# A change to a kernel

A Trainium2 kernel in Tile for eight cores. Each change is traced through the code before it is run; then its result is given, and at the end why.

## The inputs

From the reference program:

~~~python
kernel_name = 'mk_cond_resid_d2_seqx_r4_062244'
~~~

The reference program's inputs, by name, type and shape, before any split over the cores:

~~~text
x: bfloat16 [8, 512, 256]
cond_1024: bfloat16 [8, 256]
L0_cond_Wx: bfloat16 [256, 1024]
L0_cond_Wh: bfloat16 [256, 1024]
L0_cond_b: bfloat16 [1024]
L1_cond_w_W: bfloat16 [512, 512]
L1_cond_w_b: bfloat16 [512]
L1_cond_wx_W: bfloat16 [256, 256]
L1_cond_wx_b: bfloat16 [256]
L1_cond_wh_W: bfloat16 [256, 256]
L1_cond_wh_b: bfloat16 [256]
~~~

## The kernel

This version passes the check below.

~~~python
from contextlib import ExitStack
import numpy as np
from concourse import bass, mybir
from concourse.masks import make_identity
BF = mybir.dt.bfloat16
F32 = mybir.dt.float32
I32 = mybir.dt.int32
ACT = mybir.ActivationFunctionType
ALU = mybir.AluOpType
AX = mybir.AxisListType
ET = mybir.EngineType
T, D = 512, 256
L = 8
N = T // L
SWEEPS = 3
G0 = 3
TOL = 2.0 ** -8
GROUPS = [list(range(8))]
def input_shard_spec():
    return {
        "x": (("core_a", "core_b", "hbm"), None, None),
        "cond_1024": (("core_a", "core_b", "hbm"), None),
    }
def kernel(tc, ins, outs):
    nc = tc.nc
    out = outs[0]
    x, cond = ins["x"], ins["cond_1024"]
    with ExitStack() as es:
        pool = es.enter_context(tc.sbuf_pool(name="const", bufs=1))
        sb = es.enter_context(tc.sbuf_pool(name="work", bufs=3))
        ps = es.enter_context(tc.psum_pool(name="ps", bufs=1))
        xt = pool.tile([128, 4, D], BF, name="xt")
        wx0 = pool.tile([128, 2, 1024], BF, name="wx0")
        wh0 = pool.tile([128, 2, 1024], BF, name="wh0")
        w1 = pool.tile([128, 4, 512], BF, name="w1")
        wx1 = pool.tile([128, 2, 256], BF, name="wx1")
        wh1 = pool.tile([128, 2, 256], BF, name="wh1")
        rowsA = pool.tile([128, 128], BF, name="rowsA")
        rowsB = pool.tile([128, 128], BF, name="rowsB")
        ct = pool.tile([128, 2], BF, name="ct")
        idt = pool.tile([128, 128], BF, name="idt")
        warm = pool.tile([128, 1], F32, name="warm")
        zeros = pool.tile([128, 128], BF, name="zeros")
        nc.vector.memset(rowsA[:], 0.0)
        nc.vector.memset(zeros[:], 0.0)
        make_identity(nc, idt[:])
        nc.gpsimd.memset(rowsB[:], 0.0)
        row = lambda a: a.rearrange("(m p) -> m p", p=128)
        with tc.manual_schedule(engines={ET.SP, ET.Activation}):
            def columns(w, n, m, e):
                cols = slice(m * 128, e * 128)
                nc.sync.dma_start(out=w[:, :, cols], in_=ins[n].rearrange("(k p) m -> p k m", p=128)[:, :, cols])
            nc.scalar.activation(warm[:], zeros[:, 0:1], ACT.Sigmoid)
            xj = x[0].rearrange("(p j) d -> p j d", j=4)
            nc.sync.dma_start(out=xt[:, 0:2], in_=xj[:, 0:2])
            columns(wx0, "L0_cond_Wx", 6, 8)
            nc.sync.dma_start(out=rowsA[0:8, :], in_=row(ins["L0_cond_b"]))
            columns(wx0, "L0_cond_Wx", 0, 2)
            columns(wx0, "L0_cond_Wx", 4, 6)
            nc.sync.dma_start(out=xt[:, 2:4], in_=xj[:, 2:4])
            columns(wx0, "L0_cond_Wx", 2, 4)
            for m, e in ((6, 8), (0, 4), (4, 6)):
                columns(wh0, "L0_cond_Wh", m, e)
            nc.sync.dma_start(out=rowsB[0:4, :], in_=row(ins["L1_cond_w_b"]))
            nc.sync.dma_start(out=rowsB[4:6, :], in_=row(ins["L1_cond_wh_b"]))
            nc.sync.dma_start(out=rowsB[6:8, :], in_=row(ins["L1_cond_wx_b"]))
            nc.sync.dma_start(out=w1[:], in_=ins["L1_cond_w_W"].rearrange("(k p) m -> p k m", p=128))
            nc.sync.dma_start(out=wx1[:], in_=ins["L1_cond_wx_W"].rearrange("(k p) m -> p k m", p=128))
            nc.sync.dma_start(out=wh1[:], in_=ins["L1_cond_wh_W"].rearrange("(k p) m -> p k m", p=128))
        with nc.allow_non_contiguous_dma(reason="256 values"):
            nc.gpsimd.dma_start(out=ct[:], in_=cond[0].rearrange("(k p) -> p k", p=128))
        ones = pool.tile([128, 1], BF, name="ones")
        nc.gpsimd.memset(ones[:], 1.0)
        xT = pool.tile([128, 2, L, N], BF, name="xT")
        xW = pool.tile([128, L, 8, N], BF, name="xW")
        ind = pool.tile([128, 8, 128], BF, name="ind")
        HB, GH, CB = ([None] + [pool.tile([128, 2, N + 2], BF, name=f"{n}{p}") for p in range(1, SWEEPS + 1)]
                      for n in ("HB", "GH", "CB"))
        START, END = slice(1, N + 1), slice(2, N + 2)
        PIECES = [(0, 2), (2, 1), (3, 1), (4, 1), (5, 1), (6, 1), (7, 1)]
        Y = [pool.tile([n * N, D], BF, name=f"Y{s}") for s, n in PIECES]
        every = [pool.tile([n * N, 8, D], BF, name=f"every{s}") for s, n in PIECES]
        bA = pool.tile([128, 8], F32, name="bA")
        mx = pool.tile([1, 1], F32, name="mx")
        mxs = pool.tile([1, 8], F32, name="mxs")
        sl = lambda m: slice(m * 128, (m + 1) * 128)
        GATE = {"g": 6, "i": 0, "f": 2, "o": 4}
        def mm(dst, w, rhs):
            nc.tensor.matmul(dst, w, rhs, start=False, stop=True, skip_group_check=True)
        def inject(dst, src, w=None):
            nc.tensor.matmul(dst, idt[:] if w is None else w, src, start=True, stop=False, skip_group_check=True)
        with tc.manual_schedule(engines={ET.PE, ET.Activation, ET.DVE, ET.Pool}):
            nc.vector.tensor_copy(ind[:], idt[:, 0:8].unsqueeze(2).to_broadcast([128, 8, 128]))
            for p in range(1, SWEEPS + 1):
                nc.gpsimd.memset(CB[p][:, :, 1:2], 0.0)
            ys = [pool.tile([128, 2, 2, N], BF, name=f"y{s}") for s, n in PIECES[:-1]]
            lasts = {n: pool.tile([128, 2, 2, N], BF, name=f"last_{n}") for n in ("x2", "zh", "ut")}
            for y in [*ys[1:], *lasts.values()]:
                nc.gpsimd.memset(y[:, :, 1], 0.0)
            wt = ps.tile([128, 128], F32, name="wt", tag="o")
            for i in range(18):
                nc.tensor.matmul(wt[:], zeros[:], zeros[:], start=True, stop=True)
            tps, halves = {}, (slice(0, 2), slice(2, 4))
            def x_turn(i):
                if i == 1:
                    both = ps.tile([128, 2, 2, 128], BF, name="tp1", tag="t")
                for k in range(2):
                    tps[i, k] = both[:, k] if i == 1 else ps.tile([128, 2, 128], BF, name=f"tp0{k}", tag="gi"[k])[:]
                    for j in range(2):
                        nc.tensor.transpose(tps[i, k][:, j], xt[:, 2 * i + j, k * 128:(k + 1) * 128], idt[:])
            def x_copy(i, engines, ks=(0, 1), hss=(0, 1)):
                js = halves[i]
                for hs in hss:
                    for k in ks:
                        eng = nc.vector.tensor_copy if engines[k] == "v" else nc.scalar.copy
                        eng(xT[:, k, hs * 4 + js.start:hs * 4 + js.stop, :],
                            tps[i, k].rearrange("p j (c h) -> p h j c", h=2)[:, hs])
            x_turn(0)
            x_copy(0, "vs")
            blocks = {}
            def x_bias(key, quarter, ms, tag):
                if key not in blocks:
                    blocks[key] = ps.tile([128, 4, 2, N], F32, name="pt", tag=tag), quarter, ms[0]
                pt, _, m0 = blocks[key]
                inject(pt[:, ms[0] - m0:ms[-1] + 1 - m0], ind[:, ms[0]:ms[-1] + 1, :], rowsA[:])
            def x_part(key, quarter, ms, tag, bias=True):
                if bias:
                    x_bias(key, quarter, ms, tag)
                elif key not in blocks:
                    blocks[key] = ps.tile([128, 4, 2, N], F32, name="pt", tag=tag), quarter, ms[0]
                pt, _, m0 = blocks[key]
                st = slice(2 * quarter, 2 * quarter + 2)
                for m in ms:
                    for k in range(2):
                        nc.tensor.matmul(pt[:, m - m0], wx0[:, k, sl(m)], xT[:, k, st, :],
                                         start=(bias is False and k == 0), stop=(k == 1), skip_group_check=True)
            def evac(eng, key, e=slice(0, 2), ms=slice(0, 4)):
                pt, quarter, m0 = blocks[key]
                if isinstance(ms, int):
                    ms = slice(0, ms)
                n = ms.stop - ms.start
                dst = xW[:, 2 * quarter + e.start:2 * quarter + e.stop, m0 + ms.start:m0 + ms.stop, :].rearrange("p s m c -> p m s c")
                src = pt[:, ms, e, :]
                if eng == "b":
                    bias = bA[:, m0 + ms.start:m0 + ms.stop].unsqueeze(2).unsqueeze(3).to_broadcast([128, n, e.stop - e.start, N])
                    nc.vector.tensor_tensor(dst, src, bias, ALU.add)
                elif eng == "sb":
                    for m in range(n):
                        col = m0 + ms.start + m
                        nc.scalar.activation(dst[:, m], src[:, m], ACT.Identity, bias=bA[:, col:col + 1])
                else:
                    (nc.vector.tensor_copy if eng == "v" else nc.scalar.copy)(dst, src)
            E0, E1 = slice(0, 1), slice(1, 2)
            IF, OG = range(0, 4), range(4, 8)
            def beside(tick, place):
                match tick, place:
                    case 0, "c":
                        evac("v", "g", E1, 2)
                        x_copy(1, "vv", [0], [0])
                    case 0, "th":
                        evac("s", "o", E1, 2)
                        evac("s", "if", E1, slice(2, 4))
                    case 0, "h":
                        nc.vector.tensor_copy(bA[:], bt[:])
                        x_copy(1, "vv", [0], [1])
                        x_copy(1, "vv", [1])
                        evac("v", "g", E0, 2)
                    case 1, "so":
                        evac("s", "if", E0)
                    case 1, "pe":
                        x_part("og1", 1, OG, "t", bias=False)
                        x_part("if1", 1, IF, "QP")
                    case 1, "c":
                        evac("b", "og1", E0)
                    case 1, "th":
                        evac("s", "if1", E0, slice(0, 2))
                        evac("s", "if1", E0, slice(2, 4))
                    case 1, "h":
                        evac("v", "o", E0, 2)
                        evac("b", "og1", E1)
                    case 2, "so":
                        evac("s", "if1", E1)
                    case 2, "pe":
                        x_part("if2", 2, IF, "R", bias=False)
                        x_part("og2", 2, OG, "z", bias=False)
                    case 2, "h":
                        evac("b", "if2", E0)
                        evac("b", "og2", E0)
                    case 3, "pe":
                        x_part("og3", 3, OG, "QP", bias=False)
                        x_part("if3", 3, (0, 1), "t")
                    case 3, "c":
                        evac("b", "if2", E1)
                    case 3, "th":
                        evac("sb", "og3", ms=slice(0, 2))
                    case 3, "h":
                        evac("b", "og2", E1)
                        evac("b", "og3", ms=slice(2, 4))
                    case 4, "z":
                        x_part("if3", 3, (2, 3), "t")
                    case 5, "so":
                        evac("s", "if3", E0)
                    case 6, "so":
                        evac("s", "if3", E1)
                        for B in (*HB[1:], *GH[1:]):
                            nc.gpsimd.tensor_copy(B[:, :, 1:2], ct[:].unsqueeze(2))
            def inject_gate(n, s):
                bank = ps.tile([128, 2, N], F32, name=f"p{n}", tag=n)
                inject(bank[:], xW[:, s, GATE[n]:GATE[n] + 2, :])
                return bank
            def inject_r():
                R = ps.tile([128, 2, N], F32, name="R", tag="R")
                inject(R[:], ind[:, 0:2, 0:N], rowsB[:])
                return R
            tile = lambda name: sb.tile([128, 2, N], BF, name=name)
            steps = []
            st = (None, None, None)
            for p in range(SWEEPS):
                if p > 0:
                    st = tuple(B[p][:, :, START] for B in (HB, CB, GH))
                for s in range(L):
                    if s == L - 1:
                        new = tuple(B[p + 1][:, :, END] for B in (HB, CB, GH))
                    else:
                        new = tuple(tile(n)[:] for n in ("hn", "cn", "gn"))
                    if p == 0 and s < G0:
                        new = (new[0], new[1], None)
                    steps.append((s, st, new, p == SWEEPS - 1, p > 0 or s >= G0))
                    st = new
            gap = {i: (B, sb.tile([128, 2, N - 1], BF, name=f"dd{i}"), sb.tile([128, 2, N - 1], BF, name=f"d2{i}"))
                   for i, B in enumerate((HB, CB, GH))}
            def gap_diff(i):
                B, dd, _ = gap[i]
                nc.vector.tensor_tensor(dd[:], B[SWEEPS - 1][:, :, 2:N + 1], B[SWEEPS][:, :, 2:N + 1], ALU.subtract)
            def gap_square(i):
                _, dd, d2 = gap[i]
                nc.vector.tensor_tensor(d2[:], dd[:], dd[:], ALU.mult)
            HELD = len(PIECES) - 3
            def store(eng, q):
                s, n = PIECES[q]
                for e in range(n):
                    eng.dma_start(out=out.rearrange("r (c s) d -> s c r d", s=L)[s + e], in_=every[q][e * N:(e + 1) * N])
            def send(cc, q):
                inc = cc.remote_dma_broadcast_einops(every[q][:], Y[q][:], remote_sem=cc.sems[q], repeat="R p d -> S p R d")
                cc.wait_inc(cc.sems[q], inc, acquire=[every[q][:]])
                if q != HELD:
                    store(nc.sync, q)
            gt0 = {}
            x_bias("g", 0, (6, 7), "QP")
            x_bias("if", 0, (0, 1), "R")
            for key, n, ms, tag in (("g", "g", (6, 7), "QP"), ("if", "i", (0, 1), "R"), ("o", "o", (4, 5), "z")):
                x_part(key, 0, ms, tag, bias=True if n == "o" else None)
                gt0[n] = tile(f"s{n}")
                nc.scalar.activation(gt0[n][:], blocks[key][0][:, 0:2, 0, :], ACT.Tanh if n == "g" else ACT.Sigmoid)
                if n == "i":
                    evac("s", "if", E1, 2)
            x_turn(1)
            bt = ps.tile([128, 8], BF, name="bt", tag="o")
            nc.tensor.transpose(bt[:], rowsA[0:8, :], idt[:8, :8])
            x_part("if", 0, (2, 3), "R")
            nt = len(steps)
            with tc.collective(replica_groups=GROUPS, shared_outs=[e[:] for e in every] + [mxs[:]], sems=len(PIECES) + 1) as cc:
                banks = x2 = pend = R = None
                copies, parts = [], [None, None]
                def product(dst, w, rhs):
                    for m in range(2):
                        for k in range(2):
                            mm(dst[:, m], w(k, m), rhs[:, k])
                RX, RG = (lambda k, m: w1[:, k, sl(m)]), (lambda k, m: w1[:, 2 + k, sl(m)])
                ZX, ZG = (lambda k, m: w1[:, k, sl(2 + m)]), (lambda k, m: w1[:, 2 + k, sl(2 + m)])
                QG, PX = (lambda k, m: wh1[:, k, sl(m)]), (lambda k, m: wx1[:, k, sl(m)])
                def emit_y(s, between=lambda: None):
                    q = next(i for i, (a, n) in enumerate(PIECES) if a + n - 1 == s) if any(a + n - 1 == s for a, n in PIECES) else None
                    if q is None:
                        between()
                        return
                    n = PIECES[q][1]
                    tp = ps.tile([128, D], BF, name="tpo", tag="f" if s == L - 2 else "t")
                    for k in range(2):
                        if k == 1:
                            between()
                        nc.tensor.transpose(tp[:, k * 128:(k + 1) * 128], ys[q][:, k], idt[:])
                    def copy():
                        (nc.vector.tensor_copy if s == L - 2 else nc.scalar.copy)(Y[q][:], tp[0:n * N])
                        send(cc, q)
                    copies.append(copy)
                for tick in range(nt):
                    gru = tick > 0 and steps[tick - 1][4]
                    s, (h, c, _), (hn, cn, _), _, _ = steps[tick]
                    if h is None:
                        gt = gt0
                    else:
                        gt = {}
                        for n in "gifo":
                            if n not in banks:
                                banks[n] = inject_gate(n, s)
                            product(banks[n], lambda k, m: wh0[:, k, sl(GATE[n] + m)], h)
                        for n in "gifo":
                            gt[n] = tile(f"s{n}")
                            nc.scalar.activation(gt[n][:], banks[n][:], ACT.Tanh if n == "g" else ACT.Sigmoid)
                    while copies:
                        copies.pop()()
                    beside(tick, "so")
                    if pend is not None:
                        pend()
                        pend = None
                    beside(tick, "pe")
                    if c is None:
                        nc.vector.tensor_tensor(cn, gt["i"][:], gt["g"][:], ALU.mult)
                    else:
                        t1, t2 = tile("t1"), tile("t2")
                        nc.vector.tensor_tensor(t1[:], gt["i"][:], gt["g"][:], ALU.mult)
                        nc.vector.tensor_tensor(t2[:], gt["f"][:], c, ALU.mult)
                        nc.vector.tensor_tensor(cn, t1[:], t2[:], ALU.add)
                    beside(tick, "c")
                    if gru:
                        s1, (_, _, g), (_, _, gn), emit, _ = steps[tick - 1]
                        if R is None:
                            R = inject_r()
                        product(R, RX, x2)
                        QP = ps.tile([128, 4, N], F32, name="QP", tag="QP")
                        inject(QP[:], ind[:, 4:8, 0:N], rowsB[:])
                        product(QP[:, 2:4], PX, x2)
                        if g is not None:
                            product(R, RG, g)
                            product(QP, QG, g)
                        Z = ps.tile([128, 2, N], F32, name="Z", tag="z")
                        inject(Z[:], ind[:, 2:4, 0:N], rowsB[:])
                        product(Z, ZX, x2)
                        if g is not None:
                            product(Z, ZG, g)
                        beside(tick, "z")
                        rr = tile("rr")
                        nc.scalar.activation(rr[:], R[:], ACT.Sigmoid)
                        R = None
                    th = tile("th")
                    nc.scalar.activation(th[:], cn, ACT.Tanh)
                    beside(tick, "th")
                    if gru:
                        z = tile("z")
                        nc.scalar.activation(z[:], Z[:], ACT.Sigmoid)
                        rq = tile("rq")
                        nc.vector.tensor_tensor(rq[:], rr[:], QP[:, 0:2], ALU.mult)
                    def add_rq():
                        mm(QP[:, 2:4], idt[:], rq[:])
                    if gru and tick == G0 + 1:
                        add_rq()
                    if tick + 1 < nt:
                        banks = {n: inject_gate(n, steps[tick + 1][0]) for n in {0: "gi", 1: "g"}.get(tick, "gifo")}
                    if gru:
                        R = inject_r()
                    if tick > 1 and steps[tick - 2][3]:
                        if tick == nt - 1:
                            add_rq()
                            emit_y(steps[tick - 2][0])
                        else:
                            emit_y(steps[tick - 2][0], add_rq)
                    elif gru and tick != G0 + 1:
                        add_rq()
                    nc.vector.tensor_tensor(hn, gt["o"][:], th[:], ALU.mult)
                    if steps[tick][4]:
                        x2n = tile("x2") if tick + 1 < nt else lasts["x2"][:, :, 0]
                        nc.vector.tensor_tensor(x2n[:, :], xT[:, :, s, :], hn, ALU.add)
                    beside(tick, "h")
                    if gru:
                        tm = tile("tm")
                        nc.scalar.activation(tm[:], QP[:, 2:4], ACT.Tanh)
                        u = tile("u")
                        nc.vector.tensor_scalar(u[:], z[:], -1.0, 1.0, ALU.mult, ALU.add)
                        zh = None
                        if g is not None:
                            zh = tile("zh")
                            nc.vector.tensor_tensor(zh[:], z[:], g, ALU.mult)
                        def pend(u=u, tm=tm, zh=zh, gn=gn, x2=x2, s1=s1, emit=emit):
                            if zh is None:
                                nc.vector.tensor_tensor(gn, u[:], tm[:], ALU.mult)
                                return
                            ut = tile("ut")
                            nc.vector.tensor_tensor(ut[:], u[:], tm[:], ALU.mult)
                            parts[:] = zh, ut
                            nc.vector.tensor_tensor(gn, zh[:], ut[:], ALU.add)
                            if emit:
                                q = [i for i, (a, n) in enumerate(PIECES) if a <= s1][-1]
                                first, n = PIECES[q]
                                (nc.vector if s1 == L - 2 else nc.gpsimd).tensor_tensor(ys[q][:, :, s1 - first], x2[:, :], gn, ALU.add)
                    if steps[tick][4]:
                        x2 = x2n
                while copies:
                    copies.pop()()
                pend()
                _, (_, _, g), (_, _, gn), _, _ = steps[-1]
                product(R, RX, x2)
                P, Q, Z = (ps.tile([128, 2, N], F32, name=n, tag=t) for n, t in (("P", "o"), ("Q", "QP"), ("Z", "z")))
                inject(P[:], ind[:, 6:8, 0:N], rowsB[:])
                product(R, RG, parts[0])
                inject(Q[:], ind[:, 4:6, 0:N], rowsB[:])
                product(R, RG, parts[1])
                rr, z, rq, tm, u = (tile(n) for n in ("rr", "z", "rq", "tm", "u"))
                nc.scalar.activation(rr[:], R[:], ACT.Sigmoid)
                product(P, PX, x2)
                product(Q, QG, g)
                inject(Z[:], ind[:, 2:4, 0:N], rowsB[:])
                product(Z, ZX, x2)
                product(Z, ZG, g)
                nc.scalar.activation(z[:], Z[:], ACT.Sigmoid)
                gap_diff(0)
                gap_diff(1)
                nc.vector.tensor_tensor(rq[:], rr[:], Q[:], ALU.mult)
                emit_y(L - 2)
                yt = [ps.tile([128, 128], F32, name=f"yt{k}", tag="gi"[k]) for k in range(2)]
                for k in range(2):
                    nc.tensor.matmul(yt[k][:], lasts["x2"][:, k], idt[:], start=True, stop=False, skip_group_check=True)
                mm(P[:], idt[:], rq[:])
                nc.scalar.activation(tm[:], P[:], ACT.Tanh)
                gap_square(0)
                copies.pop()()
                nc.vector.tensor_scalar(u[:], z[:], -1.0, 1.0, ALU.mult, ALU.add)
                zh, ut = (lasts[n][:, :, 0] for n in ("zh", "ut"))
                nc.vector.tensor_tensor(zh, z[:], g, ALU.mult)
                for k in range(2):
                    mm(yt[k][:], lasts["zh"][:, k], idt[:])
                nc.vector.tensor_tensor(ut, u[:], tm[:], ALU.mult)
                for k in range(2):
                    mm(yt[k][:], lasts["ut"][:, k], idt[:])
                nc.vector.tensor_tensor(gn, zh, ut, ALU.add)
                nc.scalar.copy(Y[-1][:, 0:128], yt[0][0:N])
                store(nc.scalar, HELD)
                nc.vector.tensor_copy(Y[-1][:, 128:], yt[1][0:N])
                send(cc, len(PIECES) - 1)
                gap_diff(2)
                gap_square(1)
                gap_square(2)
                sums = ps.tile([1, 3, N - 1], F32, name="sums", tag="t")
                for i in range(3):
                    for k in range(2):
                        nc.tensor.matmul(sums[:, i], ones[:], gap[i][2][:, k], start=(k == 0), stop=(k == 1), skip_group_check=True)
                nc.vector.tensor_reduce(mx[:], sums[:], AX.XY, ALU.max)
                inc = cc.remote_dma_broadcast_einops(mxs[:], mx[:], remote_sem=cc.sems[-1], repeat="R p f -> S p (R f)")
                cc.wait_inc(cc.sems[-1], inc, acquire=[mxs[:]])
            top = pool.tile([1, 1], F32, name="top")
            nc.vector.tensor_reduce(top[:], mxs[:], AX.X, ALU.max)
            v = nc.values_load(top[0:1, 0:1].bitcast(I32), min_val=0, max_val=2 ** 31 - 1)
            with tc.If(v > int(np.float32(D * TOL ** 2).view(np.int32)), preferred_fallthrough_block=False):
                xo = pool.tile([128, 2, T], BF, name="xo")
                wo = pool.tile([128, 8, T], BF, name="wo")
                yo = pool.tile([128, 2, T], BF, name="yo")
                nc.vector.tensor_copy(xo[:].rearrange("p k (c s) -> p k s c", s=L), xT[:])
                for m in range(8):
                    nc.vector.tensor_copy(wo[:, m].rearrange("p (c s) -> p s c", s=L), xW[:, :, m])
                one = lambda name, n=2: pool.tile([128, n, 1], BF, name=name)
                h, c, g = one("h1"), one("c1"), one("g1")
                nc.vector.tensor_copy(h[:], HB[1][:, :, 1:2])
                nc.vector.tensor_copy(g[:], HB[1][:, :, 1:2])
                nc.vector.memset(c[:], 0.0)
                xi, wi, gs, gg, t1, t2, th, x2, fu, rq, tm, dl, yi = (
                    one(f"o{i}", n) for i, n in enumerate((2, 8, 6, 2, 2, 2, 2, 2, 4, 2, 2, 2, 2)))
                with tc.For_i(0, T, 1) as i:
                    nc.vector.tensor_copy(xi[:], xo[:, :, bass.ds(i, 1)])
                    nc.vector.tensor_copy(wi[:], wo[:, :, bass.ds(i, 1)])
                    A = ps.tile([128, 8, 1], F32, name="A", tag="i")
                    inject(A[:], wi[:])
                    for m in range(8):
                        for k in range(2):
                            mm(A[:, m], wh0[:, k, sl(m)], h[:, k])
                    nc.scalar.activation(gs[:], A[:, 0:6], ACT.Sigmoid)
                    nc.scalar.activation(gg[:], A[:, 6:8], ACT.Tanh)
                    nc.vector.tensor_tensor(t1[:], gs[:, 0:2], gg[:], ALU.mult)
                    nc.vector.tensor_tensor(t2[:], gs[:, 2:4], c[:], ALU.mult)
                    nc.vector.tensor_tensor(c[:], t1[:], t2[:], ALU.add)
                    nc.scalar.activation(th[:], c[:], ACT.Tanh)
                    nc.vector.tensor_tensor(h[:], gs[:, 4:6], th[:], ALU.mult)
                    nc.vector.tensor_tensor(x2[:], xi[:], h[:], ALU.add)
                    G = ps.tile([128, 8, 1], F32, name="G", tag="R")
                    inject(G[:], ind[:, :, 0:1], rowsB[:])
                    for m in range(2):
                        for k in range(2):
                            mm(G[:, 4 + m], wh1[:, k, sl(m)], g[:, k])
                            mm(G[:, 6 + m], wx1[:, k, sl(m)], x2[:, k])
                            for j in (m, 2 + m):
                                mm(G[:, j], w1[:, k, sl(j)], x2[:, k])
                                mm(G[:, j], w1[:, 2 + k, sl(j)], g[:, k])
                    nc.scalar.activation(fu[:], G[:, 0:4], ACT.Sigmoid)
                    nc.vector.tensor_tensor(rq[:], fu[:, 0:2], G[:, 4:6], ALU.mult)
                    mm(G[:, 6:8], idt[:], rq[:])
                    nc.scalar.activation(tm[:], G[:, 6:8], ACT.Tanh)
                    nc.vector.tensor_tensor(dl[:], g[:], tm[:], ALU.subtract)
                    nc.vector.tensor_tensor(dl[:], dl[:], fu[:, 2:4], ALU.mult)
                    nc.vector.tensor_tensor(g[:], tm[:], dl[:], ALU.add)
                    nc.vector.tensor_tensor(yi[:], x2[:], g[:], ALU.add)
                    nc.vector.tensor_copy(yo[:, :, bass.ds(i, 1)], yi[:])
                again = [pool.tile([128, 8, D], BF, name=f"again{j}") for j in range(4)]
                for j in range(4):
                    tp = ps.tile([128, D], BF, name="tp2", tag="t")
                    for k in range(2):
                        nc.tensor.transpose(tp[:, k * 128:(k + 1) * 128], yo[:, k, j * 128:(j + 1) * 128], idt[:])
                    nc.scalar.copy(xt[:, j], tp[:])
                with tc.collective(replica_groups=GROUPS, shared_outs=[a[:] for a in again], sems=4) as cc:
                    for j in range(4):
                        inc = cc.remote_dma_broadcast_einops(again[j][:], xt[:, j], remote_sem=cc.sems[j], repeat="R p d -> S p R d")
                        cc.wait_inc(cc.sems[j], inc, acquire=[again[j][:]])
                        nc.sync.dma_start(out=out.rearrange("r (j p) d -> j p r d", j=4)[j], in_=again[j][:])
~~~

## The check

Each version is built for the chip and then run in the instruction-level simulator with its race detector on. The run must end, and the outputs must be finite and agree with the reference within bounds. A version can fail by a data race, a semaphore race, a deadlock, NaN or inf, wrong values, a read of memory that it has not written, or a refusal by the build. The simulator fills memory that was never written with NaN and refuses most reads of bytes that still belong to an earlier tile. Tile gives a tile its slot at its first write; tiles of one tag take their slots in the order in which the code first writes them, while other ready work may be reordered; a deadlock over slots is found when the kernel is built. The race detector takes semaphore waits and drains, with what follows from them, as order. Queue order serves between TensorE's matmuls and transposes, except in the row-tile case below; on another engine it does not order a compute instruction's write after an earlier compute instruction's read, whatever the distance. It also counts as data races, when nothing orders them, two engines on one PSUM bank and 32-partition quadrant, reads included; two matmuls from different row tiles of one tiling mode into one bank and quadrant; and two Pool instructions in which different Q7 cores both read or both write the same 16 partitions, the cores being counted from each operand's start partition. A wait on an engine's compute instruction covers its earlier compute instructions. Most reads of SBUF or PSUM bytes last written under another tensor's name are refused, padding included.

## Change 1, to the kernel above

~~~diff
--- before.py
+++ after.py
@@ -57,10 +57,12 @@
             nc.sync.dma_start(out=rowsA[0:8, :], in_=row(ins["L0_cond_b"]))
             columns(wx0, "L0_cond_Wx", 0, 2)
             columns(wx0, "L0_cond_Wx", 4, 6)
+            columns(wh0, "L0_cond_Wh", 6, 8)
+            columns(wx0, "L0_cond_Wx", 2, 4)
+            columns(wh0, "L0_cond_Wh", 0, 2)
+            columns(wh0, "L0_cond_Wh", 2, 4)
             nc.sync.dma_start(out=xt[:, 2:4], in_=xj[:, 2:4])
-            columns(wx0, "L0_cond_Wx", 2, 4)
-            for m, e in ((6, 8), (0, 4), (4, 6)):
-                columns(wh0, "L0_cond_Wh", m, e)
+            columns(wh0, "L0_cond_Wh", 4, 6)
             nc.sync.dma_start(out=rowsB[0:4, :], in_=row(ins["L1_cond_w_b"]))
             nc.sync.dma_start(out=rowsB[4:6, :], in_=row(ins["L1_cond_wh_b"]))
             nc.sync.dma_start(out=rowsB[6:8, :], in_=row(ins["L1_cond_wx_b"]))
@@ -105,7 +107,7 @@
                 if i == 1:
                     both = ps.tile([128, 2, 2, 128], BF, name="tp1", tag="t")
                 for k in range(2):
-                    tps[i, k] = both[:, k] if i == 1 else ps.tile([128, 2, 128], BF, name=f"tp0{k}", tag="gi"[k])[:]
+                    tps[i, k] = both[:, k] if i == 1 else ps.tile([128, 2, 128], BF, name=f"tp0{k}", tag="ft"[k])[:]
                     for j in range(2):
                         nc.tensor.transpose(tps[i, k][:, j], xt[:, 2 * i + j, k * 128:(k + 1) * 128], idt[:])
             def x_copy(i, engines, ks=(0, 1), hss=(0, 1)):
@@ -118,90 +120,98 @@
             x_turn(0)
             x_copy(0, "vs")
             blocks = {}
-            def x_bias(key, quarter, ms, tag):
-                if key not in blocks:
-                    blocks[key] = ps.tile([128, 4, 2, N], F32, name="pt", tag=tag), quarter, ms[0]
-                pt, _, m0 = blocks[key]
-                inject(pt[:, ms[0] - m0:ms[-1] + 1 - m0], ind[:, ms[0]:ms[-1] + 1, :], rowsA[:])
-            def x_part(key, quarter, ms, tag, bias=True):
+            def x_block(key, steps, ms, tag):
+                blocks[key] = ps.tile([128, len(ms), len(steps), N], F32, name="pt", tag=tag), steps, ms[0]
+            def x_bias(key, ms):
+                pt, steps, m0 = blocks[key]
+                inject(pt[:, ms[0] - m0:ms[-1] + 1 - m0], ind[:, ms[0]:ms[-1] + 1, 0:len(steps) * N], rowsA[:])
+            def x_part(key, ms, bias=True):
                 if bias:
-                    x_bias(key, quarter, ms, tag)
-                elif key not in blocks:
-                    blocks[key] = ps.tile([128, 4, 2, N], F32, name="pt", tag=tag), quarter, ms[0]
-                pt, _, m0 = blocks[key]
-                st = slice(2 * quarter, 2 * quarter + 2)
-                for m in ms:
-                    for k in range(2):
-                        nc.tensor.matmul(pt[:, m - m0], wx0[:, k, sl(m)], xT[:, k, st, :],
-                                         start=(bias is False and k == 0), stop=(k == 1), skip_group_check=True)
-            def evac(eng, key, e=slice(0, 2), ms=slice(0, 4)):
-                pt, quarter, m0 = blocks[key]
-                if isinstance(ms, int):
-                    ms = slice(0, ms)
-                n = ms.stop - ms.start
-                dst = xW[:, 2 * quarter + e.start:2 * quarter + e.stop, m0 + ms.start:m0 + ms.stop, :].rearrange("p s m c -> p m s c")
-                src = pt[:, ms, e, :]
+                    x_bias(key, ms)
+                pt, steps, m0 = blocks[key]
+                for k in range(2):
+                    for m in ms:
+                        nc.tensor.matmul(pt[:, m - m0], wx0[:, k, sl(m)], xT[:, k, steps[0]:steps[-1] + 1, :],
+                                         start=(bias is False and k == 0 and m == ms[0]), stop=(k == 1), skip_group_check=True)
+            def evac(eng, key, ms=None, es=None):
+                pt, steps, m0 = blocks[key]
+                ms, es = ms or range(m0, m0 + pt.shape[1]), es or range(len(steps))
+                m, e = slice(ms[0], ms[-1] + 1), slice(es[0], es[-1] + 1)
+                dst = xW[:, steps[0] + e.start:steps[0] + e.stop, m, :].rearrange("p s m c -> p m s c")
+                src = pt[:, ms[0] - m0:ms[-1] + 1 - m0, e, :]
                 if eng == "b":
-                    bias = bA[:, m0 + ms.start:m0 + ms.stop].unsqueeze(2).unsqueeze(3).to_broadcast([128, n, e.stop - e.start, N])
+                    bias = bA[:, m].unsqueeze(2).unsqueeze(3).to_broadcast([128, len(ms), len(es), N])
                     nc.vector.tensor_tensor(dst, src, bias, ALU.add)
-                elif eng == "sb":
-                    for m in range(n):
-                        col = m0 + ms.start + m
-                        nc.scalar.activation(dst[:, m], src[:, m], ACT.Identity, bias=bA[:, col:col + 1])
                 else:
                     (nc.vector.tensor_copy if eng == "v" else nc.scalar.copy)(dst, src)
-            E0, E1 = slice(0, 1), slice(1, 2)
+            COLS = {n: range(m, m + 2) for n, m in GATE.items()}
             IF, OG = range(0, 4), range(4, 8)
+            E0, E1 = range(0, 1), range(1, 2)
+            def direct(s, gates, bias=True):
+                for n in gates:
+                    if (n, s) not in blocks:
+                        x_block((n, s), [s], COLS[n], n)
+                    x_part((n, s), COLS[n], bias)
             def beside(tick, place):
                 match tick, place:
                     case 0, "c":
-                        evac("v", "g", E1, 2)
-                        x_copy(1, "vv", [0], [0])
+                        evac("v", ("g", 1))
                     case 0, "th":
-                        evac("s", "o", E1, 2)
-                        evac("s", "if", E1, slice(2, 4))
+                        evac("s", ("i", 1))
+                        evac("s", ("o", 1))
                     case 0, "h":
-                        nc.vector.tensor_copy(bA[:], bt[:])
-                        x_copy(1, "vv", [0], [1])
-                        x_copy(1, "vv", [1])
-                        evac("v", "g", E0, 2)
-                    case 1, "so":
-                        evac("s", "if", E0)
+                        evac("v", "o0")
+                        evac("v", ("f", 1))
+                        evac("v", "g0")
+                    case 1, "o":
+                        x_part("if0", COLS["f"])
+                        x_block("og2", [4, 5], OG, "z")
+                        x_part("og2", COLS["o"], False)
+                        x_turn(1)
+                        x_part("og2", COLS["g"], False)
+                    case 1, "sf":
+                        evac("s", "if0")
+                        x_copy(1, "vs", [1], [0])
                     case 1, "pe":
-                        x_part("og1", 1, OG, "t", bias=False)
-                        x_part("if1", 1, IF, "QP")
+                        x_block("if2", [4, 5], IF, "QP")
+                        x_part("if2", IF, False)
+                        direct(2, "gifo")
                     case 1, "c":
-                        evac("b", "og1", E0)
+                        x_copy(1, "vs", [0])
                     case 1, "th":
-                        evac("s", "if1", E0, slice(0, 2))
-                        evac("s", "if1", E0, slice(2, 4))
+                        evac("s", ("g", 2))
+                        evac("s", ("i", 2))
                     case 1, "h":
-                        evac("v", "o", E0, 2)
-                        evac("b", "og1", E1)
+                        evac("v", ("f", 2))
+                        evac("v", ("o", 2))
+                        x_copy(1, "vv", [1], [1])
+                        evac("b", "og2", es=E0)
+                    case 2, "pe":
+                        direct(3, "gifo")
+                        x_block("og3", [6, 7], OG, "R")
+                        x_part("og3", OG)
                     case 2, "so":
-                        evac("s", "if1", E1)
-                    case 2, "pe":
-                        x_part("if2", 2, IF, "R", bias=False)
-                        x_part("og2", 2, OG, "z", bias=False)
+                        evac("s", ("g", 3))
+                        evac("s", ("i", 3))
+                    case 2, "c":
+                        evac("v", ("f", 3))
+                        evac("v", ("o", 3))
                     case 2, "h":
-                        evac("b", "if2", E0)
-                        evac("b", "og2", E0)
+                        evac("b", "og2", es=E1)
+                        evac("b", "if2", es=E0)
                     case 3, "pe":
-                        x_part("og3", 3, OG, "QP", bias=False)
-                        x_part("if3", 3, (0, 1), "t")
+                        x_block("if3", [6, 7], IF, "t")
+                        x_part("if3", IF, False)
+                    case 3, "so":
+                        evac("s", "og3", es=E0)
                     case 3, "c":
-                        evac("b", "if2", E1)
+                        evac("b", "if2", es=E1)
                     case 3, "th":
-                        evac("sb", "og3", ms=slice(0, 2))
+                        evac("s", "og3", es=E1)
                     case 3, "h":
-                        evac("b", "og2", E1)
-                        evac("b", "og3", ms=slice(2, 4))
-                    case 4, "z":
-                        x_part("if3", 3, (2, 3), "t")
-                    case 5, "so":
-                        evac("s", "if3", E0)
+                        evac("b", "if3", es=E0)
+                        evac("b", "if3", es=E1)
                     case 6, "so":
-                        evac("s", "if3", E1)
                         for B in (*HB[1:], *GH[1:]):
                             nc.gpsimd.tensor_copy(B[:, :, 1:2], ct[:].unsqueeze(2))
             def inject_gate(n, s):
@@ -246,18 +256,25 @@
                 if q != HELD:
                     store(nc.sync, q)
             gt0 = {}
-            x_bias("g", 0, (6, 7), "QP")
-            x_bias("if", 0, (0, 1), "R")
-            for key, n, ms, tag in (("g", "g", (6, 7), "QP"), ("if", "i", (0, 1), "R"), ("o", "o", (4, 5), "z")):
-                x_part(key, 0, ms, tag, bias=True if n == "o" else None)
+            x_block("g0", [0], COLS["g"], "QP")
+            x_block("if0", [0], IF, "R")
+            x_block("o0", [0], COLS["o"], "z")
+            first = (("g", "g0"), ("i", "if0"), ("o", "o0"))
+            for n, key in first:
+                x_bias(key, COLS[n])
+            bt = ps.tile([128, 8], BF, name="bt", tag="o")
+            nc.tensor.transpose(bt[:], rowsA[0:8, :], idt[:8, :8])
+            nc.vector.tensor_copy(bA[:], bt[:])
+            for n, key in first:
+                if n == "o":
+                    for a in "gi":
+                        x_block((a, 1), [1], COLS[a], a)
+                        x_bias((a, 1), COLS[a])
+                x_part(key, COLS[n], None)
                 gt0[n] = tile(f"s{n}")
                 nc.scalar.activation(gt0[n][:], blocks[key][0][:, 0:2, 0, :], ACT.Tanh if n == "g" else ACT.Sigmoid)
-                if n == "i":
-                    evac("s", "if", E1, 2)
-            x_turn(1)
-            bt = ps.tile([128, 8], BF, name="bt", tag="o")
-            nc.tensor.transpose(bt[:], rowsA[0:8, :], idt[:8, :8])
-            x_part("if", 0, (2, 3), "R")
+            direct(1, "gi", None)
+            direct(1, "of")
             nt = len(steps)
             with tc.collective(replica_groups=GROUPS, shared_outs=[e[:] for e in every] + [mxs[:]], sems=len(PIECES) + 1) as cc:
                 banks = x2 = pend = R = None
@@ -292,19 +309,21 @@
                     else:
                         gt = {}
                         for n in "gifo":
-                            if n not in banks:
-                                banks[n] = inject_gate(n, s)
+                            if n == "o":
+                                beside(tick, "o")
                             product(banks[n], lambda k, m: wh0[:, k, sl(GATE[n] + m)], h)
                         for n in "gifo":
                             gt[n] = tile(f"s{n}")
                             nc.scalar.activation(gt[n][:], banks[n][:], ACT.Tanh if n == "g" else ACT.Sigmoid)
+                            if n == "f":
+                                beside(tick, "sf")
                     while copies:
                         copies.pop()()
+                    beside(tick, "pe")
                     beside(tick, "so")
                     if pend is not None:
                         pend()
                         pend = None
-                    beside(tick, "pe")
                     if c is None:
                         nc.vector.tensor_tensor(cn, gt["i"][:], gt["g"][:], ALU.mult)
                     else:
@@ -346,7 +365,7 @@
                     if gru and tick == G0 + 1:
                         add_rq()
                     if tick + 1 < nt:
-                        banks = {n: inject_gate(n, steps[tick + 1][0]) for n in {0: "gi", 1: "g"}.get(tick, "gifo")}
+                        banks = {n: blocks[n, tick + 1][0][:, :, 0, :] if tick < 3 else inject_gate(n, steps[tick + 1][0]) for n in "gifo"}
                     if gru:
                         R = inject_r()
                     if tick > 1 and steps[tick - 2][3]:
~~~

### Trace

1. Hunks in order.
 - The SP DMA queue is reordered: `wh0` columns are split (6,8), (0,2), (2,4), (4,6), and `xt[:, 2:4]` moves later.
 - `x_turn(0)` uses PSUM tags "f" and "t" instead of "g" and "i".
 - `x_block` is new, and `x_bias`, `x_part` and `evac` are rewritten with step lists. `direct` is new and puts per-step gate blocks in tags g, i, f, o.
 - The `beside` table is rewritten, with new places "o" and "sf". `x_turn(1)` and its copies move to tick 1.
 - The prologue builds `g0` (QP), `if0` (R), `o0` (z), `bt` (o), and blocks (g,1), (i,1), (o,1), (f,1).
 - The tick loop drops the lazy `inject_gate`, and "pe" now comes before "so".
 - `banks` comes from `blocks[n, tick + 1]` for ticks 0 to 2.

2. DMA hunk: are all `wh0` and `wx0` columns still loaded? `wx0` gets 6-8, 0-2, 4-6 and 2-4. `wh0` gets 6-8, 0-2, 2-4 and 4-6. Each column is written once, ahead of its readers in the code, and Tile inserts the waits. Coverage is complete.

3. Tags, one slot each.
 - "f": tp00, then (f,1). tp00 is read by `x_copy(0, "vs")` before that.
 - "t": tp01, `tp1` at tick 1, then `if3` at tick 3. The last read of `tp1` is at tick 1 "h".
 - "o": `wt`, `bt`, (o,1). `bt` is read by the `bA` copy before `direct(1, "of")`.
 - "z": `o0`, evacuated at tick 0 "h", then `og2` at tick 1 "o", finished at tick 2 "h". `Z` comes at tick 4, the first gru tick, since `steps[tick - 1][4]` needs s >= 3.
 - "QP": `g0`, evacuated at tick 0 "h", then `if2` at tick 1, finished at tick 3 "c".
 - "R": `if0`, evacuated at tick 1 "sf", then `og3` at tick 2, finished at tick 3 "th".
 Every earlier tile's last reader precedes the next first write in code order, so no slot cycle appears.

4. Accumulation bits. In `x_part` with `bias=False`, `start` is true only at k=0, m=ms[0]. The Trainium skill's PSUM page says such a matmul clears the bits of the whole bank over the quadrants written, and later matmuls without it overwrite where bits are clear. For `if2`, m=0 clears, m=1..3 at k=0 overwrite, and k=1 adds. The loop order is k outside m, so each k=0 write precedes its k=1 write.
 For `og2`, the o columns finish both k before the g columns' start at m=6 clears the bank. No further matmul touches the o columns, so their data stay.
 For `if0`, the f inject at tick 1 clears bits after the i columns are complete. In the prologue, `bias=None` gives no start, and `x_bias` supplied it. The sums are sound given valid operands.

5. Gate banks: is x plus bias saved before Wh·h is added? (g,1) is copied out at tick 0 "c", (i,1) and (o,1) at "th", (f,1) at "h". The products into them come in tick 1. For (n,2), the evacuations sit at tick 1 "th" and "h", and products at tick 2. For (n,3), they sit at tick 2 "so" and "c", and products at tick 3. The new tiles (n,2) are first written at tick 1 "pe", after the four activations of that tick read the (n,1) banks. xW[4] is filled by `og2` (tick 1 "h") and `if2` (tick 2 "h") before the inject of tick 3. Ordering holds here.

6. Which steps of `xT` exist when? `x_copy` writes `xT[:, k, hs * 4 + js.start:hs * 4 + js.stop, :]`. For i=0, js=0:2, so hs=0 gives steps 0,1 and hs=1 gives steps 4,5. For i=1, js=2:4, so hs=0 gives steps 2,3 and hs=1 gives steps 6,7. Blocks for steps 0, 1, 4 and 5 need only `x_turn(0)`. `og2` and `if2` over `[4, 5]` are therefore supplied.

7. Steps 2 and 3 need `x_copy(1, ...)` with hs=0 for both k. The tick 1 calls that matter here, in traced order, are as follows.
 - "o": `x_turn(1)` fills `tp1`.
 - "sf": `x_copy(1, "vs", [1], [0])`, so k=1, hs=0, on ScalarE. `xT[:, 1, 2:4]` is written.
 - "pe": `direct(2, "gifo")`.
 - "so": no tick 1 case remains.
 - "c": `x_copy(1, "vs", [0])`, so k=0, both hs, on VectorE. `xT[:, 0, 2:4]` and `xT[:, 0, 6:8]` are written.
 - "h": `x_copy(1, "vv", [1], [1])`, so k=1, hs=1.

8. Does `direct(2, ...)` read k=0 before "c"? `direct` calls `x_part((n, 2), COLS[n], True)`. After the bias inject its loop begins with k=0 and issues a matmul whose moving operand is `xT[:, k, steps[0]:steps[-1] + 1, :]`, that is `xT[:, 0, 2:3, :]`. In the loop, `beside(tick, "pe")` stands before the `cn` arithmetic, and `beside(tick, "c")` after it. The writer of `xT[:, 0, 2]` is thus traced after its reader.

9. Could something else have written those bytes? `xT` is a const-pool tile with no memset. `x_copy(0, "vs")` covered steps 0, 1, 4 and 5 only, and "sf" covered k=1 only. Nothing printed writes k=0 at step 2 earlier. In the preceding version the copies stood at tick 0, and that removal is not compensated.

10. Could scheduling rescue it? Tile takes dependences from trace order, so the later VectorE copy becomes a write after a read and must wait for the matmul. The read stays first on every schedule. It is not a race, because that dependence is tracked, nor a deadlock, because the matmul waits for nothing later.

11. The remaining places. Step 3's `direct(3, "gifo")` and `og3` are at tick 2 "pe", after all copies of tick 1, so their `xT` reads are supplied. `if3` at tick 3 likewise. `bA` is written in the prologue before the first "b" evacuation. The `evac` ranges map to xW columns 0 to 7 for all eight steps.

12. Consequence. The four gate blocks of step 2 are formed from never-written bytes, which the simulator holds as NaN. If that read itself were let through, NaN would spread into PSUM. The bad read is met first, before any output, and is certain on every schedule. No other fault was found. The forecast is a failure on an unwritten read at tick 1's "pe", with NaN as the second way it might be reported.

Verdict before the run: it reads memory that it has not written, or goes out of bounds (chance of passing: 4 in 100).

### Result

The version read memory that it had not written, or went out of bounds.

~~~text
concourse.bass_interp.WorkerFailure: Worker process crashed during simulation: 1 (exit code 1), 2 (exit code 1), 3 (exit code 1), 4 (exit code 1), 5 (exit code 1), 6 (exit code 1), 7 (exit code 1), 8 (exit code 1)
Worker 1 raised RuntimeError: Attempt to read data for sbuf tensor xT_146 (id: 19) accessed memory that's uninitialized
(The other workers' errors are in this exception's `raised`, and on stderr.)
~~~

## Trying a fix

Steps 7 to 9 hold: the uninitialized read of `xT_146` is the moving operand `xT[:, 0, 2:3, :]` of `direct(2, "gifo")` at tick 1's "pe", whose only writer, `x_copy(1, "vs", [0])`, stands at "c". A repair can write k=0, hs=0 before "pe"; "sf" already does so for k=1.

~~~diff
--- before.py
+++ after.py
@@ -172,5 +172,5 @@
                     case 1, "sf":
                         evac("s", "if0")
-                        x_copy(1, "vs", [1], [0])
+                        x_copy(1, "vs", [0, 1], [0])
                     case 1, "pe":
                         x_block("if2", [4, 5], IF, "QP")
@@ -178,5 +178,5 @@
                         direct(2, "gifo")
                     case 1, "c":
-                        x_copy(1, "vs", [0])
+                        x_copy(1, "vs", [0], [1])
                     case 1, "th":
                         evac("s", ("g", 2))
~~~

At "sf" both halves of k now fill steps 2 and 3 before `direct(2, "gifo")` and `direct(3, "gifo")`. Steps 6 and 7 are filled at "c" and "h", before `og3` at tick 2. VectorE and ScalarE both read the bank of `tp1`, which Tile serializes. No tile or tag is added. The first fault could still hide a wrong value in the rewritten blocks, but recounting the banks and the columns of `xW` shows none. Chance of passing: 90 in 100.

The patched version passed the check.

The run confirms that the k=0, hs=0 copy at "sf" supplies the missing bytes and that no second fault stops the check; it was not run on a chip. The patch cures the fault and keeps the change. The copy now stands on VectorE ahead of the `cn` arithmetic, while the hs=1 copy stays at "c". By the code, the start of `case 1, "pe"` would also serve, but it was not run. Moving hs=1 was not needed, so it stays untested.

## Why change 1 failed

What decides is the check's own rule that SBUF which was never written may as a rule not be read as a matmul's moving operand, together with Tile taking its dependences from the order of the code. Before the change, `x_copy(1, "vv", [0], [0])` at tick 0's "c" and `x_copy(1, "vv", [1])` at tick 0's "h" stood ahead of `x_part("og1", 1, OG, "t", bias=False)` at tick 1.

By the code, a chip would multiply whatever SBUF held there and compute step 2 from it. That is harm, though not run.

The trace in hindsight. The forecast was right. Steps 7 and 8 decided it, by listing the tick 1 calls in their order. Step 9 excluded an earlier writer, and step 10 excluded a rescue by scheduling.

The result settles step 12's order: the refused read was reported first, not NaN. The pass of the patched version, in which only the k=0, hs=0 copy is called earlier, shows that the check finds no second fault in the tag reuse of step 3 or the accumulation flags of step 4. The trace named none. No step rested on left-out lines.

To carry over. When a copy into a tile and its consumers are moved between named places of a tick loop, list the places in the order in which the loop calls them, and check for each k and step slice that the copy is traced before the first matmul that reads it.
